# A change to a kernel

A Trainium2 kernel in raw Bass. Each change is traced through the code before it is run; then its result is given, and at the end why.

## The inputs

From the reference program:

~~~python
kernel_name = 'mk_cond_resid_d4_seqx_r8_183e9a'
~~~

The reference program's inputs, by name, type and shape:

~~~text
x: float32 [8, 128, 512]
itok_Bx16_0_63: int32 [8, 16]
itok_B_207_1644: int32 [8]
itok_B_0_4: int32 [8]
itok_B_0_7: int32 [8]
itok_B_2_6: int32 [8]
L0_cond_Wq: float32 [4096, 512]
L0_cond_Wk: float32 [1024, 512]
L0_cond_Wv: float32 [1024, 512]
L0_cond_Wo: float32 [512, 4096]
L0_cond_q_norm_w: float32 [128]
L0_cond_k_norm_w: float32 [128]
L0_cond_k_cache: float32 [64, 32, 8, 128]
L0_cond_v_cache: float32 [64, 32, 8, 128]
L1_cond_weight: float32 [512, 512]
L1_cond_lora_A: float32 [5, 512, 32]
L1_cond_lora_B_w: float32 [512, 32]
L2_cond_W: float32 [512, 512]
L2_cond_Wr: float32 [8, 512]
L2_cond_A: float32 [8, 16, 512]
L2_cond_B: float32 [8, 512, 16]
L3_cond_W_gate: float32 [1376, 512]
L3_cond_W_up: float32 [1376, 512]
L3_cond_W_down: float32 [512, 1376]
L3_cond_A_gate: float32 [1, 16, 16, 512]
L3_cond_B_gate: float32 [1, 16, 1376, 16]
L3_cond_A_up: float32 [1, 16, 16, 512]
L3_cond_B_up: float32 [1, 16, 1376, 16]
L3_cond_A_down: float32 [1, 16, 16, 1376]
L3_cond_B_down: float32 [1, 16, 512, 16]
~~~

## The kernel

This version passes the check below. Parts that the changes do not touch are left out, as marked.

~~~python
from contextlib import ExitStack
import numpy as np
import concourse.bass as bass
from concourse import mybir
F32 = mybir.dt.float32
F32R = mybir.dt.float32r
I32 = mybir.dt.int32
BF16 = mybir.dt.bfloat16
ALU = mybir.AluOpType
ACT = mybir.ActivationFunctionType
P = 128
B, S, HID = 8, 128, 512
D, HQ, HK = 128, 32, 8
REP = HQ // HK
# ... lines 15 to 17 left out
KC = KEYS // P
HALF = KEYS // 2
DC = HID // P
NT = HK * B
# ... lines 22 to 34 left out
LORA1_SCALE = 0.5
E, R2 = 8, 16
LANG_BIAS, LORA2_SCALE = 5.0, 2.0
ER = E * R2
# ... lines 39 to 41 left out
FT = -(-F // P)
FP = FT * P
HB = B // 2
HT = HB * S
QB = HB // 2
NQ = B // QB
F_GATE, F_UP, F_DOWN, F_DOWN_A = 0, DC * P, 2 * DC * P, 2 * DC * P + HID
FW = F_DOWN_A + HB * R3
BY_ROWS = 3 * B + 2
GU, DN, DA = slice(0, F_DOWN), slice(F_DOWN, F_DOWN_A), slice(F_DOWN_A, FW)
def ds(i, n=1):
    return bass.ds(i, n)
def build(nc, t, out):
    ctx = ExitStack()
    with ctx:
        def sb(name, shape, dt=F32, where=ctx):
            return where.enter_context(nc.sbuf_tensor(name, shape, dt))
        def sem(name):
            return ctx.enter_context(nc.semaphore(name))
        ident = sb("ident", [P, P])
        spare = sb("spare", [P, 32])
        acc = sb("acc", [P, B, HID])
        banks = ctx.enter_context(nc.psum_tensor("banks", [P, 8, 512], F32))
# ... lines 65 to 116 left out
        mid = ExitStack()
        w1_raw = sb("w1_raw", [P, DC * HID], where=mid)
        w2_raw = sb("w2_raw", [P, DC * HID], where=mid)
        a1_raw = sb("a1_raw", [P, B, DC, R1], where=mid)
        ra_raw = sb("ra_raw", [P, DC, E + ER], where=mid)
# ... lines 122 to 129 stand in the diff
        above = sb("above", [P, E, E], where=mid)
        equal = sb("equal", [P, E, E], where=mid)
# ... lines 132 to 134 left out
        logits = sb("logits", [P, E], where=mid)
        top = sb("top", [P, 1], where=mid)
        rank = sb("rank", [P, E], where=mid)
        expl = sb("expl", [P, E], where=mid)
        gate = sb("gate", [P, E], where=mid)
        gsum = sb("gsum", [P, 1], where=mid)
# ... lines 141 to 165 stand in the diff
        sb("below_w1", [P, 2 * GW], where=ffn)
        fw_pair = [fw_pair0, sb("fw_pair1", [P, 2 * FW], F32R, where=ffn)]
        fb_rows = [fb_rows0, sb("fb_rows1", [P, 2, 2, P], F32R, where=ffn)]
        td_pair = sb("td_pair", [P, 2, HT], F32R, where=ffn)
        sb("below_w2", [P, GW + 384], where=ffn)
        act_pair = [sb(f"act_pair{i}", [P, 2, HT], F32R, where=ffn) for i in range(2)]
        sig = sb("sig", [P, HT], where=ffn)
        gsig = sb("gsig", [P, HT], where=ffn)
        act_f = sb("act_f", [P, HT], where=ffn)
        ffn.close()
        fw_raw = [w2_raw[:, 0:FW], w1_raw[:, 0:FW]]
# ... lines 177 to 186 stand in the diff
        s_rows = [sem(f"s_rows{i}") for i in range(2)]
        s_trig0, s_trig1, s_trig = sem("s_trig0"), sem("s_trig1"), sem("s_trig")
# ... lines 189 to 221 left out
        masked = sem("masked")
# ... lines 223 to 230 left out
        added = sem("added")
# ... lines 232 to 239 left out
        x1t_done, x1t_hi, x1t_lo = sem("x1t_done"), sem("x1t_hi"), sem("x1t_lo")
        low_done, low_hi, low_lo = sem("low_done"), sem("low_hi"), sem("low_lo")
        y1_done = sem("y1_done")
        x2_done, x2t_done, x2t_hi, x2t_lo = sem("x2_done"), sem("x2t_done"), sem("x2t_hi"), sem("x2t_lo")
        hl_done = sem("hl_done")
        gates = sem("gates")
        exp_done = sem("exp_done")
        hgt_done, hgt_hi, hgt_lo = sem("hgt_done"), sem("hgt_hi"), sem("hgt_lo")
# ... lines 248 to 254 stand in the diff
        fb_hi, fb_lo = sem("fb_hi"), sem("fb_lo")
        dn_hi, dn_lo = sem("dn_hi"), sem("dn_lo")
# ... lines 257 to 259 left out
        tg_done, tg_own, tg_hi, tg_lo = sem("tg_done"), sem("tg_own"), sem("tg_hi"), sem("tg_lo")
# ... lines 261 to 265 left out
        ffn_done, ffn_added = sem("ffn_done"), sem("ffn_added")
# ... lines 267 to 269 left out
        def product(e, dst, lhs, rhs, first, last):
            e.matmul(dst, lhs(0), rhs(0), start=first, stop=False)
            e.matmul(dst, lhs(0), rhs(1), start=False, stop=False)
            return e.matmul(dst, lhs(1), rhs(0), start=False, stop=last)
# ... lines 274 to 282 left out
        def issue_page(e, g, par, j, page, at=0):
            a = PSIZE * (j % 4)
            e.dma_start(kv_raw[a:a + PSIZE, par, j // 4, at:2 * D],
                        t["kv"][ds(g), ds(page), :, at:2 * D].rearrange("g a s n -> s (g a) n")).then_inc(s_kvin[par], 16)
        def load_trig(e, b, length, done):
            e.dma_start(trig[:, b, :], t["trig"][ds(length, S), :]).then_inc(done, 16)
# ... lines 289 to 300 left out
        def _(sp):
            def load_x(n, par):
                sp.dma_start(x_raw[:, par, :], t["xT"][ds(n % B), :, :].rearrange("a p n -> p (a n)")).then_inc(s_xin[par], 16)
            def load_w(m, par):
                sp.dma_start(w_raw[:, par, :], t["w_att"][ds(m), :, :].rearrange("a p n -> p (a n)")).then_inc(s_win[par], 16)
# ... lines 306 to 383 left out
            for b in range(B):
                half, q, bq = b // HB, (b % HB) // QB, b % QB
# ... lines 386 to 390 left out
            for b in range(B):
                rows = slice(b * R3, (b + 1) * R3)
# ... lines 393 to 399 left out
            def load_fw(m, par):
                raw, half, ft = fw_raw[par], m // FT, m % FT
# ... lines 402 to 413 left out
                rows = slice(half * HB * R3, (half + 1) * HB * R3)
# ... lines 415 to 424 left out
        def _(pool):
# ... lines 426 to 516 left out
            def a1_split(b):
                rows = a1_rows[b % 2]
                raw = a1_raw[:, b]
                if b == 0:
                    pool.wait_ge(s_a1, 16 * B)
                    pool.wait_ge(q_done, NT)
                if b >= 2:
                    pool.wait_ge(low_done, b - 1)
                for k in range(3):
                    last = pool.tensor_copy(rows[:, :, k, :], raw)
                last.then_inc(a1_hi, 1)
                pool.wait_ge(a1_hi, b + 1)
                pool.tensor_tensor(rows[:, :, 3, :], raw, rows[:, :, 0, :].bitcast(F32), ALU.subtract).then_inc(a1_lo, 1)
            a1_split(0)
            a1_split(1)
            v_low(NT - 1, 1)
            for c in range(DC):
                w2_low(c)
# ... lines 535 to 543 stand in the diff
                for k in range(3):
                    last = pool.tensor_copy(ga_rows[:, :, :, k, bq, :], ga_raw(bq))
            last.then_inc(ga_hi, 1)
            pool.wait_ge(ga_hi, 1)
            for bq in range(QB):
# ... lines 549 to 556 stand in the diff
                                   ALU.subtract).then_inc(gu_lo, 1)
            def dn_low(m, par):
                pool.wait_ge(dn_hi, m + 1)
                pool.tensor_tensor(fw_pair[par][:, FW:FW + HB * R3], fw_raw[par][:, DA],
# ... lines 561 to 566 left out
            pool.wait_ge(gates, GSTEPS * (B - 2))
# ... lines 568 to 571 left out
        def _(act):
            def copy_q(n):
# ... lines 574 to 577 left out
                act.activation(q_sb[:].rearrange("p h d -> p (h d)"), q_ps, ACT.Copy).then_inc(q_copied, 1)
# ... lines 579 to 583 left out
            def copy_kv(n, par):
# ... lines 585 to 588 left out
                act.activation(kv_raw[:, par, KC - 1, :], misc_ps[:, 0:2 * D], ACT.Copy).then_inc(kv_copied, 1)
                act.wait_ge(kv_copied, n + 1)
                act.activation(squares[:], kv_raw[:, par, KC - 1, 0:D], ACT.Square, accum_out=k_ss[:]).then_inc(k_sq, 1)
            def x_high(n, par):
# ... lines 593 to 595 left out
                act.activation(x_pair[par][:, 0], x_raw[:, par, :].rearrange("p (c n) -> p c n", c=DC),
                               ACT.Copy).then_inc(x_hi, 1)
            def v_high(n, par):
# ... lines 599 to 601 left out
                act.activation(v_pair[par][:, 0], kv_raw[:, par, :, D:2 * D], ACT.Copy).then_inc(v_hi, 1)
            def qt_high(n):
                act.wait_ge(qt_done, n + 1)
                act.activation(qt_pair[:, 0].rearrange("p h n -> p (h n)"), q_ps, ACT.Copy).then_inc(qt_hi, 1)
            def kt_high(n):
                new = slice(CACHE if n >= BY_ROWS else 0, KEYS)
                act.wait_ge(kt_done, n + 2)
                if n >= BY_ROWS:
                    act.wait_ge(s_ktin[n % 2], 16 * ((n - BY_ROWS) // 2 + 1))
                    act.activation(kt_pair[:, 0, 0:CACHE], kt_raw[:, n % 2, :], ACT.Copy).then_inc(kc_hi, 1)
                act.activation(kt_pair[:, 0, new], kt_ps[:, new], ACT.Copy).then_inc(kt_hi, 1)
# ... lines 613 to 637 left out
            def step(n, par, x=True, w=True):
# ... lines 639 to 670 left out
                if n == NT - 2:
                    act.wait_ge(s_b1, 16 * 4)
                    act.activation(b1_rows[:], b1_raw[:], ACT.Copy).then_inc(b1_hi, 1)
            def boot_out_high(j):
                lo, hi = WWO + j * HID, WWO + (j + 1) * HID
                act.wait_ge(s_boot[len(BOOT_COLS)], 16)
                act.activation(w_pair[:, 0, lo:hi], out_raw[:, j, :], ACT.Copy).then_inc(boot_out_hi, 1)
            def boot_high(j):
                lo, hi = BOOT_COLS[j]
                act.wait_ge(s_boot[j], 16)
                act.activation(w_pair[:, 0, lo:hi], boot_raw[:, lo:hi], ACT.Copy).then_inc(boot_hi, 1)
            act.dma_start(first_at[:], t["first_at"]).then_inc(s_page, 16)
            act.dma_start(ident[:], t["ident"]).then_inc(s_const, 16)
            act.wait_ge(added, 1)
# ... lines 685 to 697 left out
            def to_high(dst, src, done, count, hi_sem, scale=1.0):
# ... lines 699 to 716 stand in the diff
                exponent(n, par, 1)
                x1t_high(0)
                low_high(0)
# ... lines 720 to 731 left out
                x1t_high(1)
                pt_high(n, 3)
                x2t_high(0)
# ... lines 735 to 752 stand in the diff
            def gate_up_lora_high(n):
                own_high(tg_rows[n // 2][n % 2][:], tg_own, n + 1, tg_hi)
            def down_lora_high(half):
                own_high(td_pair[:, 0], td_own, half + 1, td_hi)
            def gu_high(m, par):
                act.wait_ge(s_gu[par], 16 * 2 * (m // 2 + 1))
                if m >= 2:
                    act.wait_ge(u_done, m - 1)
# ... lines 761 to 778 stand in the diff
            def dn_high(m, par):
# ... lines 780 to 782 left out
                act.activation(fw_pair[par][:, F_DOWN:FW], fw_raw[par][:, F_DOWN:FW], ACT.Copy).then_inc(dn_hi, 1)
            def sigmoid(m):
                act.wait_ge(g_done, m + 1)
                act.activation(sig[:], g_ps, ACT.Sigmoid).then_inc(sig_done, 1)
# ... lines 787 to 791 left out
            def ff_step(m, par):
# ... lines 793 to 799 stand in the diff
                    dn_high(m - 1, 1 - par)
# ... lines 801 to 807 left out
        def _(dve):
# ... lines 809 to 816 left out
            def q_rotate(n):
# ... lines 818 to 824 left out
                dve.tensor_tensor(q_cos[:, :, h:D], q_cos[:, :, h:D], q_sin[:, :, 0:h], ALU.add).then_inc(q_rot, 1)
            def k_rope(n, par):
# ... lines 827 to 835 left out
                dst = kv_raw[:, par, KC - 1, 0:D]
                dve.tensor_tensor(dst[:, 0:h], k_cos[:, 0:h], k_sin[:, h:D], ALU.subtract)
                dve.tensor_tensor(dst[:, h:D], k_cos[:, h:D], k_sin[:, 0:h], ALU.add).then_inc(k_rot, 1)
            def low(hi_sem, count, pair, src, lo_sem):
                dve.wait_ge(hi_sem, count)
                dve.tensor_tensor(pair[1], src, pair[0].bitcast(F32), ALU.subtract).then_inc(lo_sem, 1)
# ... lines 842 to 878 left out
            def add_attention(n):
# ... lines 880 to 882 left out
                dst = acc[:, ds(n % B), :].rearrange("p a n -> p (a n)")
                dve.tensor_tensor(dst, misc_ps, dst, ALU.add).then_inc(added, 1)
            def make_tabs(b):
# ... lines 886 to 893 left out
                for k in range(2):
                    last = dve.tensor_tensor(
# ... lines 896 to 907 left out
            dve.tensor_tensor(trig_at[:], pos_at[:, 0:1], pos_at[:, 1:2], ALU.add).then_inc(rows_known, 1)
# ... lines 909 to 919 left out
            dve.tensor_scalar(seq_f[:], seq_i[:], -FAR, FAR, ALU.mult, ALU.add).then_inc(seq_done, 1)
# ... lines 921 to 962 left out
            def flat(ap):
# ... lines 964 to 987 stand in the diff
                dve.wait_ge(top_done, b + 1)
                dve.tensor_tensor(logits[:], logits[:], top[:].broadcast_to([P, E]), ALU.subtract).then_inc(gates, 1)
                every = logits[:].unsqueeze(1).broadcast_to([P, E, E])
                own = logits[:].unsqueeze(2).broadcast_to([P, E, E])
                dve.wait_ge(gates, n + 2)
                dve.tensor_tensor(above[:], every, own, ALU.is_gt)
                dve.tensor_tensor(equal[:], every, own, ALU.is_equal).then_inc(gates, 1)
                dve.wait_ge(gates, n + 3)
                dve.tensor_tensor(equal[:], equal[:], lower[:], ALU.mult).then_inc(gates, 1)
                dve.wait_ge(gates, n + 4)
                dve.tensor_tensor(above[:], above[:], equal[:], ALU.add).then_inc(gates, 1)
                dve.wait_ge(gates, n + 5)
                dve.tensor_reduce(rank[:], above[:], mybir.AxisListType.X, ALU.add).then_inc(gates, 1)
                dve.wait_ge(gates, n + 6)
                dve.wait_ge(exp_done, b + 1)
                dve.scalar_tensor_tensor(out=gate[:], in0=rank[:], scalar=1.5, in1=expl[:], op0=ALU.is_lt,
                                         op1=ALU.mult).then_inc(gates, 1)
                dve.wait_ge(gates, n + 7)
                dve.tensor_reduce(gsum[:], gate[:], mybir.AxisListType.X, ALU.add).then_inc(gates, 1)
                dve.wait_ge(gates, n + 8)
                dve.reciprocal(grec[:], gsum[:]).then_inc(gates, 1)
                dve.wait_ge(gates, n + 9)
# ... lines 1010 to 1024 stand in the diff
                mask_min(n, par, 1)
                normalise(n, 0)
                x1t_low(0)
# ... lines 1028 to 1036 left out
                rows = slice(R1, 2 * R1)
                dve.tensor_tensor(b1_rows[rows], b1_raw[rows], b1_rows[rows].bitcast(F32), ALU.subtract).then_inc(b1_lo, 1)
# ... lines 1039 to 1049 left out
                dve.tensor_tensor(lbias[:], experts[:].unsqueeze(1).broadcast_to([P, B, E]),
                                  lang_f[:].unsqueeze(2).broadcast_to([P, B, E]), ALU.is_equal).then_inc(lbias_done, 1)
# ... lines 1052 to 1073 stand in the diff
                    dve.wait_ge(*used)
                dve.tensor_tensor(own_f[:].rearrange("p (q b) n -> p q b n", b=QB),
                                  bank.rearrange("p (q b n) -> p q b n", q=2, b=QB),
                                  own_rows[:, 0:QB].unsqueeze(1).unsqueeze(3).broadcast_to([P, 2, QB, S]),
                                  ALU.mult).then_inc(tg_own, 1)
            def gate_up_lora_low(n):
                dve.wait_ge(tg_hi, n + 1)
                lows = slice(2 * QB * R3, 3 * QB * R3)
                dst = tg_rows[n // 2][n % 2]
                dve.tensor_tensor(dst[lows], own_f[lows].rearrange("p b n -> p (b n)"), dst[lows].bitcast(F32),
                                  ALU.subtract).then_inc(tg_lo, 1)
            def gate_up_lora(n, bank=tg_ps, used=None):
                gate_up_lora_own(n, bank, used)
                gate_up_lora_low(n)
            def fb_low(m, par):
                dve.wait_ge(fb_hi, m + 1)
                lows = slice(QB * R3, 2 * QB * R3)
# ... lines 1091 to 1105 stand in the diff
            def gated(m, par):
                if m:
# ... lines 1108 to 1112 left out
                dve.tensor_tensor(act_f[:], u_ps, gsig[:], ALU.mult).then_inc(act_done, 1)
                low(act_hi, m + 1, [act_pair[par][:, k] for k in range(2)], act_f[:], act_lo)
            def down_lora(half, used):
                dve.wait_ge(td_done, half + 1)
                dve.wait_ge(*used)
                dve.tensor_tensor(own_f[:], t_ps.rearrange("p (b n) -> p b n", b=HB),
                                  own_rows[:, QB:QB + HB].unsqueeze(2).broadcast_to([P, HB, S]),
                                  ALU.mult).then_inc(td_own, 1)
                low(td_hi, half + 1, [td_pair[:, j] for j in range(2)], own_f[:].rearrange("p b n -> p (b n)"), td_lo)
# ... lines 1122 to 1134 stand in the diff
                    fb_low(m, par)
                    gated(m - 1, 1 - par)
            tiles(ff_step, (2, lambda: gate_up_lora(2, used=(tg_lo, 2))), (3, lambda: gate_up_lora(3, used=(tg_lo, 3))),
# ... lines 1138 to 1143 left out
        def _(pe):
# ... lines 1145 to 1156 left out
            def project_kv(n, par):
# ... lines 1158 to 1162 left out
                elif n:
                    pe.wait_ge(added, n - 1)
# ... lines 1165 to 1177 left out
            def transpose_cached_k(n, par):
                pe.wait_ge(*kv_landed(n))
                if not (isinstance(n, int) and n == 0):
                    pe.wait_ge(masked, REP * (n - 1) + 3)
# ... lines 1182 to 1185 left out
            def transpose_new_k(n, par):
                pe.wait_ge(k_rot, n + 1)
                if n >= BY_ROWS:
                    pe.wait_ge(masked, REP * (n - 1) + 3)
                pe.transpose(kt_ps[:, CACHE:KEYS], kv_raw[:, par, KC - 1, 0:D], ident[:]).then_inc(kt_done, 1)
# ... lines 1191 to 1281 left out
            def transpose4(bank, src):
                for c in range(DC):
                    last = pe.transpose(bank[:, c * P:(c + 1) * P], src[:, c * P:(c + 1) * P], ident[:])
                return last
            def linear(dst, xt, w, chunks, stop):
                for c in chunks:
                    last = product(pe, dst, lambda k: xt[:, k, c, :], lambda k: w[:, k, c, :], c == 0,
                                   stop and c == DC - 1)
# ... lines 1290 to 1346 stand in the diff
                transpose_p(n - 1, 3)
                x1_transpose(0)
# ... lines 1349 to 1362 left out
                x2_transpose(0)
                lora1(1)
# ... lines 1365 to 1378 stand in the diff
            def gate_up_lora(half, k, bank=tg_ps):
                pe.wait_ge(ga_lo, 1)
                pe.wait_ge(x3t_lo, HB * (half + 1))
                if half and k:
                    pe.wait_ge(tg_own, 3)
                wide = 4 * QB * R3
                for q in range(2):
                    at = half * HT + q * QB * S
                    for c in range(DC):
                        rows = ga_rows[:, k * NQ + half * 2 + q, c].rearrange("p s b r -> p (s b r)")
                        x = x3t_pair[:, :, c, at:at + QB * S]
                        passes = ((P, 0), (96, 1)) if c < DC - 1 else ((96, 1), (P, 0))
                        for m, j in passes:
                            last = pe.matmul(bank[0:m, q * QB * S:(q + 1) * QB * S], rows[:, 0:m], x[:, j],
# ... lines 1393 to 1418 stand in the diff
                for k, dst, at, sem_read, sem_done in ((0, g_ps, F_GATE, gsig_done, g_done),
                                                       (1, u_ps, F_UP, act_done, u_done)):
# ... lines 1421 to 1427 stand in the diff
                                lambda j: x3t_pair[:, j, c, tokens(half)], c == 0, False)
                    if k == 0:
                        pe.wait_ge(fb_lo, m + 1)
                    if m % FT == 0:
                        pe.wait_ge(tg_lo, 2 * half + k + 1)
# ... lines 1433 to 1437 left out
            def down(m, par):
# ... lines 1439 to 1441 left out
                if m == 0:
                    pe.wait_ge(x3t_lo, B)
                if m == FT:
                    pe.wait_ge(td_own, 1)
                passes = ((P, 0), (HB * R3, 1)) if not stop else ((HB * R3, 1), (P, 0))
                for n, j in passes:
                    last = pe.matmul(t_ps[0:n], fw_pair[par][:, F_DOWN_A:F_DOWN_A + n], act_pair[par][:, j, :],
# ... lines 1449 to 1465 stand in the diff
                    pe.wait_ge(db_lo, 1)
# ... lines 1467 to 1473 stand in the diff
def rope_rows():
    inv = (1.0 / 10000.0 ** (np.arange(0, D, 2, dtype=np.float64) / D)).astype(np.float32)
    pos = np.arange(POS_END - 1 + S, dtype=np.float32)
    angle = (pos[:, None] * inv[None, :]).astype(np.float64)
    return np.concatenate([np.cos(angle), np.sin(angle)], 1).astype(np.float32)
def kernel(**inputs):
# ... lines 1480 to 1522 left out
    arrays.update({
# ... lines 1524 to 1531 left out
        "own": np.concatenate([np.kron(np.tile(np.eye(n), (P // (n * R3), 1)), np.full((R3, 1), LORA3_SCALE))
# ... lines 1533 to 1539 left out
        "fw": np.stack([gate_w, up_w, down_w]),
    })
    nc = _bacc.Bacc("TRN2", target_bir_lowering=False, num_devices=1, dynamic_dma_scratch_size=4096)
# ... lines 1543 to 1549 stand in the diff
~~~

## The check

Each version is built for the chip and then run in the instruction-level simulator with its race detector on. The run must end, and the outputs must be finite and agree with the reference within bounds. A version can fail by a data race, a semaphore race, a deadlock, NaN or inf, wrong values, a read of memory that it has not written, or a refusal by the build. The simulator fills memory that was never written with NaN and refuses most reads of bytes that still belong to an earlier tile. The race detector takes semaphore waits and drains, with what follows from them, as order. Queue order serves between TensorE's matmuls and transposes, except in the row-tile case below; on another engine it does not order a compute instruction's write after an earlier compute instruction's read, whatever the distance. It also counts as data races, when nothing orders them, two engines on one PSUM bank and 32-partition quadrant, reads included; two matmuls from different row tiles of one tiling mode into one bank and quadrant; and two Pool instructions in which different Q7 cores both read or both write the same 16 partitions, the cores being counted from each operand's start partition. A wait on an engine's compute instruction covers its earlier compute instructions. Most reads of SBUF or PSUM bytes last written under another tensor's name are refused, padding included.

## Change 1, to the kernel above

~~~diff
--- before.py
+++ after.py
@@ -122,8 +122,9 @@
         ra_pair = sb("ra_pair", [P, 2, DC, E + ER], F32R, where=mid)
         b2_raw = sb("b2_raw", [P, HID], where=mid)
         low_rows = sb("low_rows", [P, P], F32R, where=mid)
-        hgt_pair = sb("hgt_pair", [P, 2, P], F32R, where=mid)
-        hg = sb("hg", [P, E, R2], where=mid)
+        hg_odd = sb("hg_odd", [P, E, R2], where=mid)
+        sb("fill_h", [P, P], where=mid)
+        hg = [sb("hg", [P, E, R2], where=mid), hg_odd]
         own_rows = sb("own_rows", [P, 32], where=mid)
         lower = sb("lower", [P, E, E], where=mid)
         lbias = sb("lbias", [P, B, E], where=mid)
@@ -141,25 +142,26 @@
         grec = sb("grec", [P, 1], where=mid)
         sb("fill_b", [P, 48], where=mid)
         b2_pair = sb("b2_pair", [P, 2, HID], F32R, where=mid)
-        sb("fill_b2", [P, 1024], where=mid)
+        hgt_pair = sb("hgt_pair", [P, 2, HT], F32R, where=mid)
         w1_pair = sb("w1_pair", [P, 2, DC, HID], F32R, where=mid)
         b1_rows = sb("b1_rows", [P, HID], F32R, where=mid)
         b1_raw = sb("b1_raw", [P, HID], where=mid)
         x1t_pair = sb("x1t_pair", [P, 2, DC, P], F32R, where=mid)
-        x2t_pair0 = sb("x2t_pair0", [P, 2, DC, P], F32R, where=mid)
+        own_f = sb("own_f", [P, HB, S], where=mid)
+        tg_first = sb("tg_first", [P, HT], F32R, where=mid)
         a1_rows = [sb(f"a1_rows{i}", [P, DC, 4, R1], F32R, where=mid) for i in range(2)]
         d_b = sb("d_b", [P, 2, HID], where=mid)
         fb_raw = sb("fb_raw", [P, 2, 2, 2, P], where=mid)
         w2_pair = sb("w2_pair", [P, 2, DC, HID], F32R, where=mid)
+        x2t_pair = sb("x2t_pair", [P, 2, DC, HT], F32R, where=mid)
         x3t_pair = sb("x3t_pair", [P, 2, DC, B * S], F32R, where=mid)
-        x2t_pair = [x2t_pair0, sb("x2t_pair1", [P, 2, DC, P], F32R, where=mid)]
         ga_rows = sb("ga_rows", [P, 2 * NQ, DC, 4, QB, R3], F32R, where=mid)
         gu_a = sb("gu_a", [P, 2, B, DC * R3], where=mid)
         d_a = sb("d_a", [P, FT, BR], where=mid)
-        tg_rows = [[sb(f"tg_rows{i}{k}", [P, HT], F32R, where=mid) for k in range(2)] for i in range(2)]
+        tg_rows = [[tg_first if (i, k) == (0, 0) else sb(f"tg_rows{i}{k}", [P, HT], F32R, where=mid) for k in range(2)]
+                   for i in range(2)]
         fb_rows0 = sb("fb_rows0", [P, 2, 2, P], F32R, where=mid)
         fw_pair0 = sb("fw_pair0", [P, 2 * FW], F32R, where=mid)
-        own_f = sb("own_f", [P, HB, S], where=mid)
         db_pair = sb("db_pair", [P, 2, 2, HID], F32R, where=mid)
         mid.close()
         ffn = ExitStack()
@@ -177,10 +179,19 @@
         def fw_cols(par, k, cols):
             at = k * (FW + HB * R3)
             return fw_pair[par][:, at + cols.start:at + cols.stop]
-        x1t_ps, low_ps, y1_ps, x2t_ps = (banks[:, j, :] for j in (1, 2, 6, 0))
-        hl_ps, hgt_ps, y2_ps, x3t_ps = (banks[:, j, :] for j in (3, 4, 5, 7))
-        ffn_bank = [banks[:, j, :] for j in (0, 3, 4, 5)]
-        t_ps, g_ps, u_ps, tg_ps = (banks[:, j, :] for j in (7, 1, 2, 6))
+        stream = [banks[:, j, :] for j in range(DC)]
+        x1t_ps = [banks[:, 6, :]] * 2 + [banks[:, 4, :]] * (B - 2)
+        low_ps = [banks[:, 6, 0:P]] * 2 + [banks[:, 5, 0:P]] + [banks[:, 7, 0:P]] * (B - 3)
+        y1_ps = [banks[:, 0, :]] + [banks[:, 6, :]] * (B - 1)
+        hl_ps = [banks[:, 4 if b == B - 2 else 5, 0:E + ER] for b in range(B)]
+        hgt_ps = banks[:, 7, P:2 * P]
+        t_ps, g_ps, u_ps, tg_ps = (banks[:, j, :] for j in (5, 4, 7, 6))
+        def row_cols(b):
+            return slice((b % HB) * S, (b % HB + 1) * S)
+        def chunk(o):
+            return slice(o * P, (o + 1) * P)
+        def x2t_cols(b):
+            return banks[:, 0:DC, row_cols(b)]
         s_const = sem("s_const")
         s_seq = sem("s_seq")
         s_page, rows_known = sem("s_page"), sem("rows_known")
@@ -248,7 +259,7 @@
         y2_done = sem("y2_done")
         top_done = sem("top_done")
         GSTEPS = 11
-        x3_done, x3t_done, x3t_hi, x3t_lo = sem("x3_done"), sem("x3t_done"), sem("x3t_hi"), sem("x3t_lo")
+        x3t_hi, x3t_lo, x3_kept = sem("x3t_hi"), sem("x3t_lo"), sem("x3_kept")
         s_gu = [sem(f"s_gu{i}") for i in range(2)]
         s_dn = [sem(f"s_dn{i}") for i in range(2)]
         gu_hi, gu_lo = sem("gu_hi"), sem("gu_lo")
@@ -535,9 +546,10 @@
             pool.wait_ge(ra_hi, 1)
             pool.tensor_tensor(ra_pair[:, 1], ra_raw[:], ra_pair[:, 0].bitcast(F32), ALU.subtract).then_inc(ra_lo, 1)
             a1_split(2)
+            a1_split(3)
             pool.wait_ge(b2_hi, 1)
             pool.tensor_tensor(b2_pair[:, 1], b2_raw[:], b2_pair[:, 0].bitcast(F32), ALU.subtract).then_inc(b2_lo, 1)
-            for b in range(3, 6):
+            for b in range(4, B):
                 a1_split(b)
             pool.wait_ge(s_ffs, 16 * 5 * B)
             for bq in range(QB):
@@ -549,8 +561,6 @@
                 last = pool.tensor_tensor(ga_rows[:, :, :, 3, bq, :], ga_raw(bq), ga_rows[:, :, :, 0, bq, :].bitcast(F32),
                                           ALU.subtract)
             last.then_inc(ga_lo, 1)
-            for b in range(6, B):
-                a1_split(b)
             def gu_low(m, par):
                 pool.wait_ge(gu_hi, m + 1)
                 pool.tensor_tensor(fw_cols(par, 1, GU), fw_raw[par][:, GU], fw_cols(par, 0, GU).bitcast(F32),
@@ -699,18 +709,21 @@
                 act.wait_ge(done, count)
                 act.activation(dst, src, ACT.Copy, scale=scale).then_inc(hi_sem, 1)
             def x1t_high(b):
-                to_high(x1t_pair[:, 0].rearrange("p c n -> p (c n)"), x1t_ps if b else y1_ps, x1t_done, b + 1, x1t_hi)
+                to_high(x1t_pair[:, 0].rearrange("p c n -> p (c n)"), x1t_ps[b], x1t_done, b + 1, x1t_hi)
             def x2t_high(b):
-                to_high(x2t_pair[b % 2][:, 0].rearrange("p c n -> p (c n)"), x2t_ps, x2t_done, b + 1, x2t_hi)
+                to_high(x2t_pair[:, 0, :, row_cols(b)], x2t_cols(b), x2t_done, b + 1, x2t_hi)
             def low_high(b):
-                to_high(low_rows[:], (low_ps if b else y1_ps)[:, 0:P], low_done, b + 1, low_hi, LORA1_SCALE)
+                to_high(low_rows[:], low_ps[b], low_done, b + 1, low_hi, LORA1_SCALE)
             def exponent_gate(b):
                 act.wait_ge(gates, GSTEPS * b + 2)
                 act.activation(expl[:], logits[:], ACT.Exp).then_inc(exp_done, 1)
             def hgt_high(b):
-                to_high(hgt_pair[:, 0], hgt_ps[:, 0:P], hgt_done, b + 1, hgt_hi)
-            def x3t_high(b):
-                to_high(x3t_pair[:, 0, :, ds(b * S, S)], x3t_ps.rearrange("p (c n) -> p c n", c=DC), x3t_done, b + 1, x3t_hi)
+                to_high(hgt_pair[:, 0, row_cols(b)], hgt_ps, hgt_done, b + 1, hgt_hi)
+            def x3t_high(half):
+                for o in range(DC):
+                    n = half * DC + o
+                    to_high(x3t_pair[:, 0, o, ds(half * HT, HT)], stream[o], y2_done, n + 1, x3t_hi)
+                    act.activation(acc[:, n, :], stream[o], ACT.Copy).then_inc(x3_kept, 1)
             def final_step(n, par):
                 pt_high(n - 1, 3)
                 exponent(n, par, 0)
@@ -735,18 +748,16 @@
                 low_high(1)
                 o_high(n)
                 exponent_gate(0)
+                x1t_high(2)
                 to_high(b2_pair[:, 0], b2_raw[:], wo_done, NT, b2_hi)
-                hgt_high(0)
+                low_high(2)
                 x2t_high(1)
-                x1t_high(2)
             def stage(b):
-                exponent_gate(b)
-                x3t_high(b - 1)
+                x1t_high(b + 1)
+                hgt_high(b - 2)
+                exponent_gate(b - 1)
                 low_high(b + 1)
-                hgt_high(b)
-                x2t_high(b + 1)
-                if b + 2 < B:
-                    x1t_high(b + 2)
+                x2t_high(b)
             final_step(NT - 1, 1)
             def own_high(dst, done, n, hi_sem):
                 to_high(dst, own_f[:].rearrange("p b n -> p (b n)"), done, n, hi_sem)
@@ -761,18 +772,37 @@
                 act.activation(fw_cols(par, 0, GU), fw_raw[par][:, GU], ACT.Copy).then_inc(gu_hi, 1)
                 act.wait_ge(s_fbw[par], 16 * (m // 2 + 1))
                 act.activation(fb_rows[par][:], fb_raw[:, par], ACT.Copy).then_inc(fb_hi, 1)
-            for b in range(1, B - 1):
-                if b == B - 3:
-                    gu_high(0, 0)
-                stage(b)
+            stage(2)
+            stage(3)
+            x1t_high(5)
+            hgt_high(2)
+            exponent_gate(3)
+            low_high(5)
+            hgt_high(3)
+            x3t_high(0)
+            x1t_high(6)
+            x2t_high(4)
+            low_high(6)
+            x2t_high(5)
+            x1t_high(7)
+            exponent_gate(4)
+            low_high(7)
+            x2t_high(6)
+            gu_high(0, 0)
+            hgt_high(4)
+            exponent_gate(5)
+            x2t_high(7)
+            exponent_gate(6)
             gate_up_lora_high(0)
-            exponent_gate(B - 1)
+            hgt_high(5)
+            exponent_gate(7)
             act.activation(spare[:, 0:1], spare[:, 2:3], ACT.Sigmoid)
-            x3t_high(B - 2)
+            hgt_high(6)
+            hgt_high(7)
             act.wait_ge(y1_done, B)
             gu_high(1, 1)
+            x3t_high(1)
             gate_up_lora_high(1)
-            hgt_high(B - 1)
             def down_b_high():
                 act.wait_ge(s_ffs, 16 * 5 * B)
                 act.activation(db_pair[:, 0], d_b[:], ACT.Copy).then_inc(db_hi, 1)
@@ -793,7 +823,6 @@
                 if m == 1:
                     sigmoid(0)
                     dn_high(0, 0)
-                    x3t_high(B - 1)
                     act_high(0, 0)
                 else:
                     gu_high(m, par)
@@ -964,24 +993,21 @@
                 return ap.rearrange("p c n -> p (c n)")
             steps(step)
             def x1t_low(b):
-                low(x1t_hi, b + 1, [flat(x1t_pair[:, k]) for k in range(2)], x1t_ps if b else y1_ps, x1t_lo)
+                low(x1t_hi, b + 1, [flat(x1t_pair[:, k]) for k in range(2)], x1t_ps[b], x1t_lo)
             def lora1_low(b):
                 dve.wait_ge(low_hi, b + 1)
                 rows = slice(2 * R1, 3 * R1)
-                dve.scalar_tensor_tensor(out=low_rows[rows], in0=(low_ps if b else y1_ps)[rows, 0:P], scalar=LORA1_SCALE,
+                dve.scalar_tensor_tensor(out=low_rows[rows], in0=low_ps[b][rows], scalar=LORA1_SCALE,
                                          in1=low_rows[rows].bitcast(F32), op0=ALU.mult,
                                          op1=ALU.subtract).then_inc(low_lo, 1)
-            def residual(b, bank, done, end):
-                dve.wait_ge(done, b + 1)
-                dve.tensor_tensor(acc[:, b, :], bank, acc[:, b, :], ALU.add).then_inc(end, 1)
             def end_a(b):
-                residual(b, y1_ps, y1_done, x2_done)
-            def end_b(b):
-                residual(b, y2_ps, y2_done, x3_done)
+                dve.wait_ge(y1_done, b + 1)
+                dve.tensor_tensor(acc[:, b, :], y1_ps[b], acc[:, b, :], ALU.add).then_inc(x2_done, 1)
             def gating(b):
                 n = GSTEPS * b
+                hl = hl_ps[b]
                 dve.wait_ge(hl_done, b + 1)
-                dve.scalar_tensor_tensor(out=logits[:], in0=lbias[:, b, :], scalar=LANG_BIAS, in1=hl_ps[:, 0:E],
+                dve.scalar_tensor_tensor(out=logits[:], in0=lbias[:, b, :], scalar=LANG_BIAS, in1=hl[:, 0:E],
                                          op0=ALU.mult, op1=ALU.add).then_inc(gates, 1)
                 dve.wait_ge(gates, n + 1)
                 dve.tensor_reduce(top[:], logits[:], mybir.AxisListType.X, ALU.max).then_inc(top_done, 1)
@@ -1010,15 +1036,19 @@
                 dve.scalar_tensor_tensor(out=gate[:], in0=gate[:], scalar=LORA2_SCALE, in1=grec[:].broadcast_to([P, E]),
                                          op0=ALU.mult, op1=ALU.mult).then_inc(gates, 1)
                 dve.wait_ge(gates, n + 10)
-                dve.tensor_tensor(hg[:], hl_ps[:, E:E + ER].rearrange("p (e r) -> p e r", e=E),
+                if b >= 2:
+                    dve.wait_ge(hgt_done, b - 1)
+                dve.tensor_tensor(hg[b % 2][:], hl[:, E:E + ER].rearrange("p (e r) -> p e r", e=E),
                                   gate[:].unsqueeze(2).broadcast_to([P, E, R2]), ALU.mult).then_inc(gates, 1)
             def x2t_low(b):
-                low(x2t_hi, b + 1, [flat(x2t_pair[b % 2][:, k]) for k in range(2)], x2t_ps, x2t_lo)
+                low(x2t_hi, b + 1, [x2t_pair[:, k, :, row_cols(b)] for k in range(2)], x2t_cols(b), x2t_lo)
             def hgt_low(b):
-                low(hgt_hi, b + 1, [hgt_pair[:, k] for k in range(2)], hgt_ps[:, 0:P], hgt_lo)
-            def x3t_low(b):
-                low(x3t_hi, b + 1, [x3t_pair[:, k, :, ds(b * S, S)] for k in range(2)],
-                    x3t_ps.rearrange("p (c n) -> p c n", c=DC), x3t_lo)
+                low(hgt_hi, b + 1, [hgt_pair[:, k, row_cols(b)] for k in range(2)], hgt_ps, hgt_lo)
+            def x3t_low(half):
+                for o in range(DC):
+                    dve.wait_ge(x3_kept, half * DC + o + 1)
+                    low(x3t_hi, half * DC + o + 1, [x3t_pair[:, k, o, ds(half * HT, HT)] for k in range(2)],
+                        stream[o], x3t_lo)
             def final_step(n, par):
                 mask_min(n, par, 0)
                 pt_low(n - 1, 3)
@@ -1052,22 +1082,18 @@
                 o_low(n)
                 dve.wait_ge(lbias_done, 1)
                 gating(0)
+                x1t_low(2)
+                end_a(1)
                 add_attention(n)
-                end_a(1)
-                hgt_low(0)
+                lora1_low(2)
                 x2t_low(1)
-                end_b(0)
-                x1t_low(2)
             def stage(b):
-                gating(b)
+                x1t_low(b + 1)
+                hgt_low(b - 2)
+                end_a(b)
+                gating(b - 1)
                 lora1_low(b + 1)
-                x3t_low(b - 1)
-                end_a(b + 1)
-                hgt_low(b)
-                x2t_low(b + 1)
-                end_b(b)
-                if b + 2 < B:
-                    x1t_low(b + 2)
+                x2t_low(b)
             def gate_up_lora_own(n, bank=tg_ps, used=None):
                 dve.wait_ge(tg_done, n + 1)
                 if used:
@@ -1091,15 +1117,39 @@
                 dve.tensor_tensor(fb_rows[par][lows], fb_raw[lows, par], fb_rows[par][lows].bitcast(F32),
                                   ALU.subtract).then_inc(fb_lo, 1)
             final_step(NT - 1, 1)
-            for b in range(1, B - 1):
-                stage(b)
+            stage(2)
+            stage(3)
+            x1t_low(5)
+            hgt_low(2)
+            end_a(4)
+            gating(3)
+            lora1_low(5)
+            hgt_low(3)
+            x3t_low(0)
+            x1t_low(6)
+            end_a(5)
+            x2t_low(4)
+            lora1_low(6)
+            x2t_low(5)
+            x1t_low(7)
+            end_a(6)
+            gating(4)
+            lora1_low(7)
+            x2t_low(6)
+            end_a(7)
+            hgt_low(4)
+            gating(5)
+            x2t_low(7)
+            gate_up_lora_own(0)
+            gating(6)
+            gate_up_lora_low(0)
+            hgt_low(5)
+            gating(7)
+            hgt_low(6)
             fb_low(0, 0)
-            gate_up_lora(0)
-            gating(B - 1)
-            x3t_low(B - 2)
-            gate_up_lora_own(1, u_ps, (tg_lo, 1))
-            hgt_low(B - 1)
-            gate_up_lora_low(1)
+            hgt_low(7)
+            x3t_low(1)
+            gate_up_lora(1, u_ps, (tg_lo, 1))
             def gate_sigmoid(m):
                 dve.wait_ge(sig_done, m + 1)
                 dve.tensor_tensor(gsig[:], g_ps, sig[:], ALU.mult).then_inc(gsig_done, 1)
@@ -1122,13 +1172,11 @@
             def add_ffn(half):
                 for b in range(half * HB, (half + 1) * HB):
                     dve.wait_ge(ffn_done, b + 1)
-                    dve.tensor_tensor(acc[:, b, :], ffn_bank[b % HB], acc[:, b, :], ALU.add).then_inc(ffn_added, 1)
+                    dve.tensor_tensor(acc[:, b, :], stream[b % DC], acc[:, b, :], ALU.add).then_inc(ffn_added, 1)
             def down_b_low():
                 low(db_hi, 1, [db_pair[:, k] for k in range(2)], d_b[:], db_lo)
-            end_b(B - 1)
             gate_sigmoid(0)
             fb_low(1, 1)
-            x3t_low(B - 1)
             gated(0, 0)
             def ff_step(m, par):
                 if m > 1:
@@ -1290,57 +1338,82 @@
                 return last
             def x1_transpose(b):
                 pe.wait_ge(added, NT - B + b + 2)
-                if b == 1:
-                    pe.wait_ge(masked, REP * NT - 1)
-                transpose4(x1t_ps if b else y1_ps, acc[:, b, :]).then_inc(x1t_done, 1)
+                transpose4(x1t_ps[b], acc[:, b, :]).then_inc(x1t_done, 1)
             def lora1(b):
                 pe.wait_ge(x1t_lo, b + 1)
                 pe.wait_ge(a1_lo, b + 1)
-                if b == 1:
-                    pe.wait_ge(masked, REP * NT)
-                bank = low_ps if b else y1_ps
+                if b == 2:
+                    pe.wait_ge(gates, GSTEPS)
+                elif b > 2:
+                    pe.wait_ge(hgt_lo, min(b - 2, HB))
                 for c in range(DC):
                     rows = a1_rows[b % 2][:, c].rearrange("p k r -> p (k r)")
                     for m, j in ((P, 0), (3 * R1, 1)) if c < DC - 1 else ((3 * R1, 1), (P, 0)):
-                        last = pe.matmul(bank[0:m, 0:P], rows[:, 0:m], x1t_pair[:, j, c, :],
+                        last = pe.matmul(low_ps[b][0:m], rows[:, 0:m], x1t_pair[:, j, c, :],
                                          start=(c, j) == (0, 0), stop=(c, j) == (DC - 1, 0))
                 last.then_inc(low_done, 1)
             def block1(b, chunks=range(DC)):
                 if b == 0 and chunks[0] == 0:
-                    pe.wait_ge(low_lo, 1)
+                    pe.wait_ge(masked, REP * NT - 1)
                     pe.wait_ge(w1_lo, DC)
                 if b == 1:
-                    pe.wait_ge(x2_done, 1)
-                linear(y1_ps, x1t_pair, w1_pair, chunks, False)
+                    pe.wait_ge(low_lo, 2)
+                elif b:
+                    pe.wait_ge(x2_done, b)
+                linear(y1_ps[b], x1t_pair, w1_pair, chunks, False)
             def block1_lora(b):
                 pe.wait_ge(low_lo, b + 1)
                 if b == 0:
                     pe.wait_ge(b1_lo, 1)
-                pe.matmul(y1_ps, low_rows[:], b1_rows[:], start=False, stop=True).then_inc(y1_done, 1)
+                pe.matmul(y1_ps[b], low_rows[:], b1_rows[:], start=False, stop=True).then_inc(y1_done, 1)
             def x2_transpose(b):
                 pe.wait_ge(x2_done, b + 1)
-                transpose4(x2t_ps, acc[:, b, :]).then_inc(x2t_done, 1)
+                if b == 0:
+                    pe.wait_ge(masked, REP * NT)
+                if b == HB:
+                    pe.wait_ge(x3t_lo, DC)
+                elif b:
+                    pe.wait_ge(x2t_lo, b)
+                for c in range(DC):
+                    last = pe.matmul(stream[c][:, row_cols(b)], acc[:, b, chunk(c)], ident[:], is_transpose=True,
+                                     start=b % HB == 0, stop=True, skip_group_check=b % HB > 0)
+                last.then_inc(x2t_done, 1)
             def router(b):
                 pe.wait_ge(x2t_lo, b + 1)
                 if b == 0:
                     pe.wait_ge(ra_lo, 1)
-                linear(hl_ps[:, 0:E + ER], x2t_pair[b % 2], ra_pair, range(DC), True).then_inc(hl_done, 1)
+                if b == B - 2:
+                    pe.wait_ge(x1t_lo, B)
+                elif b:
+                    pe.wait_ge(gates, GSTEPS * (B - 2 if b == B - 1 else b))
+                xt = x2t_pair[:, :, :, row_cols(b)]
+                linear(hl_ps[b], xt, ra_pair, range(DC), True).then_inc(hl_done, 1)
             def hg_transpose(b):
                 pe.wait_ge(gates, GSTEPS * b + GSTEPS)
-                pe.transpose(hgt_ps[:, 0:P], hg[:].rearrange("p e r -> p (e r)"), ident[:]).then_inc(hgt_done, 1)
-            def block2(b, chunks):
                 if b == 0:
+                    pe.wait_ge(added, NT + 1)
+                else:
+                    pe.wait_ge(hgt_lo, b)
+                if b == HB - 1:
+                    pe.wait_ge(low_lo, B - 2)
+                pe.transpose(hgt_ps, hg[b % 2][:].rearrange("p e r -> p (e r)"), ident[:]).then_inc(hgt_done, 1)
+            def onto(dst, lhs, rhs):
+                for j, k in ((0, 0), (0, 1), (1, 0)):
+                    last = pe.matmul(dst, lhs(j), rhs(k), start=False, stop=True, skip_group_check=True)
+                return last
+            def block2(half, outs):
+                if half == 0 and outs[0] == 0:
                     pe.wait_ge(w2_lo, DC)
-                linear(y2_ps, x2t_pair[b % 2], w2_pair, chunks, False)
-            def block2_lora(b):
-                pe.wait_ge(hgt_lo, b + 1)
-                if b == 0:
+                pe.wait_ge(x2t_lo, HB * (half + 1))
+                for o in outs:
+                    for c in range(DC):
+                        onto(stream[o], lambda k: w2_pair[:, k, c, chunk(o)], lambda k: x2t_pair[:, k, c, :])
+            def block2_lora(half):
+                pe.wait_ge(hgt_lo, HB * (half + 1))
+                if half == 0:
                     pe.wait_ge(b2_lo, 1)
-                product(pe, y2_ps, lambda k: hgt_pair[:, k, :], lambda k: b2_pair[:, k, :],
-                        False, True).then_inc(y2_done, 1)
-            def x3_transpose(b):
-                pe.wait_ge(x3_done, b + 1)
-                transpose4(x3t_ps, acc[:, b, :]).then_inc(x3t_done, 1)
+                for o in range(DC):
+                    onto(stream[o], lambda k: b2_pair[:, k, chunk(o)], lambda k: hgt_pair[:, k, :]).then_inc(y2_done, 1)
             def final_step(n, par):
                 scores(n, 0)
                 scores(n, 1)
@@ -1365,14 +1438,11 @@
                 values(n, par, False)
                 router(0)
                 block1(1)
+                x1_transpose(2)
+                block1_lora(1)
                 project_out(n, 0, 3 * REP)
-                block1_lora(1)
-                hg_transpose(0)
-                block2(0, range(0, 2))
+                lora1(2)
                 x2_transpose(1)
-                block2(0, range(2, DC))
-                block2_lora(0)
-                x1_transpose(2)
             final_step(NT - 1, 1)
             def tokens(half):
                 return slice(half * HT, (half + 1) * HT)
@@ -1393,26 +1463,53 @@
                                              start=(c, j) == (0, 0), stop=(c, j) == (DC - 1, 0))
                 last.then_inc(tg_done, 1)
             def stage(b):
-                router(b)
-                x3_transpose(b - 1)
+                block1(b)
+                x1_transpose(b + 1)
+                block1_lora(b)
+                hg_transpose(b - 2)
+                router(b - 1)
                 lora1(b + 1)
-                block1(b + 1)
-                block1_lora(b + 1)
-                hg_transpose(b)
-                block2(b, range(0, 2))
-                x2_transpose(b + 1)
-                block2(b, range(2, DC))
-                block2_lora(b)
-                if b + 2 < B:
-                    x1_transpose(b + 2)
-            for b in range(1, B - 1):
-                stage(b)
+                x2_transpose(b)
+            stage(2)
+            stage(3)
+            block1(4)
+            x1_transpose(5)
+            block1_lora(4)
+            hg_transpose(2)
+            router(3)
+            lora1(5)
+            block2(0, range(0, 3))
+            hg_transpose(3)
+            block2(0, range(3, DC))
+            block2_lora(0)
+            block1(5)
+            x1_transpose(6)
+            block1_lora(5)
+            x2_transpose(4)
+            lora1(6)
+            block1(6)
+            x2_transpose(5)
+            x1_transpose(7)
+            block1_lora(6)
+            router(4)
+            lora1(7)
+            x2_transpose(6)
+            block1(7)
+            block1_lora(7)
+            hg_transpose(4)
+            router(5)
+            x2_transpose(7)
             gate_up_lora(0, 0)
-            router(B - 1)
-            x3_transpose(B - 2)
+            router(6)
+            router(7)
+            hg_transpose(5)
+            block2(1, range(0, 1))
+            hg_transpose(6)
+            block2(1, range(1, 3))
+            hg_transpose(7)
+            block2(1, range(3, DC))
+            block2_lora(1)
             gate_up_lora(0, 1, u_ps)
-            block2(B - 1, range(DC))
-            hg_transpose(B - 1)
             def gate_up(m, par):
                 half = m // FT
                 pe.wait_ge(gu_lo, m + 1)
@@ -1421,7 +1518,6 @@
                     if m:
                         pe.wait_ge(sem_read, m)
                     elif k:
-                        block2_lora(B - 1)
                         pe.wait_ge(tg_own, 2)
                     for c in range(DC):
                         product(pe, dst, lambda j: fw_cols(par, j, slice(at + c * P, at + (c + 1) * P)),
@@ -1449,17 +1545,17 @@
                                      start=start and j == 0, stop=stop and j == 0)
                 if stop:
                     last.then_inc(td_done, 1)
-                for j in range(HB):
+                for o in range(DC):
                     if m == FT:
-                        pe.wait_ge(ffn_added, j + 1)
-                    last = product(pe, ffn_bank[j], lambda k: act_pair[par][:, k, j * S:(j + 1) * S],
-                                   lambda k: fw_cols(par, k, DN), start, False)
+                        pe.wait_ge(ffn_added, o + 1)
+                    last = product(pe, stream[o], lambda k: fw_cols(par, k, slice(F_DOWN + o * P, F_DOWN + (o + 1) * P)),
+                                   lambda k: act_pair[par][:, k, :], start, False)
                 last.then_inc(down_done, 1)
             def down_lora(half):
                 pe.wait_ge(td_lo, half + 1)
-                for j in range(HB):
-                    product(pe, ffn_bank[j], lambda k: td_pair[:, k, j * S:(j + 1) * S],
-                            lambda k: db_pair[:, k, half, :], False, True).then_inc(ffn_done, 1)
+                for o in range(DC):
+                    product(pe, stream[o], lambda k: db_pair[:, k, half, chunk(o)], lambda k: td_pair[:, k, :],
+                            False, True).then_inc(ffn_done, 1)
             def ff_step(m, par):
                 gate_up(m, par)
                 if m == FT + 1:
@@ -1467,7 +1563,6 @@
                     down_lora(0)
                 down(m - 1, 1 - par)
             gate_up(0, 0)
-            x3_transpose(B - 1)
             tiles(ff_step, (1, lambda: gate_up_lora(1, 0)), (2, lambda: gate_up_lora(1, 1)))
             down(2 * FT - 1, 1)
             down_lora(1)
@@ -1543,7 +1638,8 @@
     arrays = {k: np.ascontiguousarray(v) for k, v in arrays.items()}
     t = {k: nc.dram_tensor(f"in_{k}", v.shape, mybir.dt.from_np(v.dtype), kind="ExternalInput").ap()
          for k, v in arrays.items()}
-    out = nc.dram_tensor("out_x", (B, S, HID), F32, kind="ExternalOutput").ap()
+    out = nc.dram_tensor("out_x", (B // HB * DC, P, HT), F32, kind="ExternalOutput").ap()
     build(nc, t, out)
     r = _run(nc, [{f"in_{k}": v for k, v in arrays.items()}], core_ids=[0])
-    return r.results[0]["out_x"]
+    y = np.asarray(r.results[0]["out_x"]).reshape(B // HB, DC, P, HB, S)
+    return np.ascontiguousarray(y.transpose(0, 3, 4, 1, 2).reshape(B, S, HID))
~~~

### Trace

1. Hunks in order.
- SBUF: `hgt_pair` becomes [2, HT] where `fill_b2` was. `hg` gets two buffers. `own_f` and `tg_first` take `x2t_pair0`'s place. One `x2t_pair` [2, DC, HT] sits below `x3t_pair`.
- PSUM: `stream` is banks 0-3. x1t is 6, 6, then 4. low is 6, 6, 5, then 7. y1 is 0, then 6. hl is 5, with 4 for b=6. hgt is bank 7 columns 128:256. t, g, u, tg are 5, 4, 7, 6.
- Semaphores: `x3_done` and `x3t_done` go, `x3_kept` comes.
- Pool: `a1_split` order.
- ACT, DVE, PE: new schedules, block 2 transposed and accumulated onto x2 in `stream`, FFN transposed.
- Host: output shape and final transpose.

2. SBUF offsets, in floats. `hg_odd` 128 + `fill_h` 128 replace `hgt_pair` 256, so `hg` stays put. `hgt_pair` 2*512 = 1024 replaces `fill_b2` 1024. `own_f` 512 + `tg_first` 512 replace `x2t_pair0` 1024. Hence `w1_pair` and `w2_pair` keep their places, and the overlay through `below_w1` and `below_w2` is unmoved. Does anything in `ffn` land on `own_f`? From `w1_pair`'s start, `fw_pair1` (3200), `fb_rows1` (512) and `td_pair` (1024) end at 4736, while `own_f` begins at 4096+512+512+1024 = 6144. `act_pair` plus three HT buffers need 3584, inside `w2_pair`'s 4096. That fits if `below_w2` still ends at `w2_pair`, and nothing moved it.

3. The end of `mid` grows by 4096-1024-512-512 = 2048 floats, 8 KiB. GW, F and lines 65 to 116 are left out, so the total cannot be formed. `x2t_pair` now lies where `x3t_pair` began and is written in the final attention step. Which attention buffer was there is left out too. Both remain open risks.

4. Accumulation bits. `x2_transpose(0)` writes four banks with `start=b % HB == 0`, clearing each bank and setting columns 0:128. b=1..3 use start False on clear columns, so they overwrite. The Trainium skill's PSUM page says an fp32 transpose sets its bits, so `onto(..., start=False)` adds to x2. Every column of the bank is written before `block2(0, ...)`, which waits `x2t_lo` 4. b=4 clears again. Operands: `w2_pair[:, k, c, chunk(o)]` as stationary gives M=128 outputs, and moving N=512 is one bank.

5. Stream readers. `x2_transpose(b)` waits `x2t_lo` b, and `x2t_low` follows `x2t_hi`, so both readers are done. At b=4, `x3t_lo` 4 covers them: DVE waits `x3_kept` and `x3t_hi` before reading bank o. Could the ACT copy into `acc[:, n, :]` overwrite live rows? It follows `y2_done`, after all transposes of that half. `down(0)` waits `x3t_lo` 8, and `add_ffn` reads `acc` after DVE's `x3_kept` waits.

6. Bank 7. `project_out` appears to use it: `hg_transpose(0)` waits `added` NT+1. `lora1(3)` waits `hgt_lo` 1. `hg_transpose(1)` follows `block1_lora(3)`, which waits `low_lo` 4. `lora1(5)` waits `hgt_lo` 3. `hg_transpose(3)` explicitly waits `low_lo` 6. `lora1(6)` and `lora1(7)` wait `hgt_lo` 4, and `hg_transpose(4)` follows `low_lo` 8. `gate_up_lora(0, 1, u_ps)` follows `hgt_lo` 8.

7. Bank 5. `lora1(2)` waits `gates` 11, so `gating(0)` has read hl. `router(1)` follows `block1_lora(2)`, which waits `low_lo` 3. Later routers wait GSTEPS*b. `router(7)` waits 66, the end of `gating(5)`, the previous user of bank 5. `t_ps` is used after `hg_transpose(7)`, at `gates` 88.

8. Banks 4 and 6. `lora1(b)` waits `x1t_lo` before the next `x1_transpose`. `router(6)` waits `x1t_lo` 8. g_ps comes after `gates` 77. y1 in bank 6: `block1(b)` waits `x2_done` b, b=1 waits `low_lo` 2, and tg follows `x2_transpose(7)` at `x2_done` 8. Is `x1_transpose(1)` in bank 6 safe against the readers of `low_ps[0]`? Its place is in lines 1349 to 1362. `block1_lora(0)` waits `low_lo` 1, which protects it if that comes first. This is not visible.

9. Early banks 0-3: `block1(0)` waits `masked` REP*NT-1, and `x2_transpose(0)` waits REP*NT. The old code used the same counts for banks 1 and 2, consistent with two score pairs. `router(0)` in bank 5 comes after `values`. Any hidden occupant of 4 or 5 cannot be shown.

10. Is there a cycle? Stage 2 on PE: block1(2) on x2_done 2, x1T(3), low_lo 3, gates 11, router(1), lora1(3), x2T(2). ACT runs x1t3, hgt0, exp1, low3, x2t2. DVE runs x1t3, hgt0, end_a2, gating1, low3, x2t2. All agree.
Middle: PE runs x2T(4), lora1(6), block1(6), x2T(5), x1T(7), router(4), lora1(7), x2T(6). ACT runs x2t4, low6, x2t5, x1t7, exp4, low7, x2t6. DVE has end_a(6) before gating(4). All compatible.
Tail: gate_up_lora(0,0) precedes router(6). DVE takes own(0), then gating(6). ACT takes exp(6), then tg high, and DVE low(0) follows gating(6). hgT5, hgT6, hgT7 match hgt high and low, with gating(7) between 5 and 6. `x3t_high(1)` comes after `gu_high(1, 1)`, which waits only on DMA.

11. Pool: `a1_split(3)` needs `low_done` 2, ahead of b2. b2 needs `wo_done`, which PE reaches without b2. `a1_split(7)` needs `low_done` 6. `ga_lo` follows, before it is needed at gate_up_lora(0,0).

12. Reuse of SBUF. `x1t_high(b+1)` follows `x1_transpose(b+1)`, which is after block1(b). `hg[b % 2]` waits `hgt_done` b-1. hgt and x2t columns for 4..7 are rewritten after block2_lora(0). `fw_pair1` waits `y1_done` B. `own_f` is first rewritten only at `tg_lo` 1.

13. Output: `acc` slot half*4+o holds [channel, token]. The host reshapes to (2, 4, P, 4, S) and transposes (0,3,4,1,2), giving batch, token, chunk, channel. Down and LoRA operands are swapped consistently, and `stream[b % DC]` matches.

14. No printed line fails. The riskiest new access is the `low_ps`/`hgt_ps` sharing of bank 7, closed by `pe.wait_ge(low_lo, B - 2)` and `pe.wait_ge(hgt_lo, min(b - 2, HB))`. The residual risk is `x2t_pair`'s new address in the last attention step, and space. The forecast is a pass.

Verdict before the run: it passes the check (chance of passing: 71 in 100).

### Result

The version passed the check. It also gave the right result on a Trainium2 chip.

## Why change 1 passed

A near version failed with a data race:

~~~text
RaceCondition: Single-core race (core 0)
WRITE(hg) without proper synchronization with prior op READ(hg) which is PE instruction #6945, but this WRITE is only synchronized with PE instructions through #6932.
Prior Instruction I-28660 :  PE Matmult wait:S[hgt_lo]>=5 out=[dt.float32@banks_set+3712:[[4096, 128], [1, 128]]] in=[dt.float32@ident_set:[[128, 128], [1, 128]], dt.float32@hg_set:[[128, 128], [1, 128]]] start_tensor_calc=True stop_tensor_calc=True is_transpose=True tile_size=(128, 128) tile_position=(0, 0)  update:S[hgt_done]++1
[cut]
~~~

From that version to this one:

~~~diff
--- before.py
+++ after.py
@@ -123,6 +123,7 @@
         b2_raw = sb("b2_raw", [P, HID], where=mid)
         low_rows = sb("low_rows", [P, P], F32R, where=mid)
-        sb("fill_h", [P, 2 * P], where=mid)
-        hg = sb("hg", [P, E, R2], where=mid)
+        hg_odd = sb("hg_odd", [P, E, R2], where=mid)
+        sb("fill_h", [P, P], where=mid)
+        hg = [sb("hg", [P, E, R2], where=mid), hg_odd]
         own_rows = sb("own_rows", [P, 32], where=mid)
         lower = sb("lower", [P, E, E], where=mid)
@@ -1036,5 +1037,7 @@
                                          op0=ALU.mult, op1=ALU.mult).then_inc(gates, 1)
                 dve.wait_ge(gates, n + 10)
-                dve.tensor_tensor(hg[:], hl[:, E:E + ER].rearrange("p (e r) -> p e r", e=E),
+                if b >= 2:
+                    dve.wait_ge(hgt_done, b - 1)
+                dve.tensor_tensor(hg[b % 2][:], hl[:, E:E + ER].rearrange("p (e r) -> p e r", e=E),
                                   gate[:].unsqueeze(2).broadcast_to([P, E, R2]), ALU.mult).then_inc(gates, 1)
             def x2t_low(b):
@@ -1394,5 +1397,5 @@
                 if b == HB - 1:
                     pe.wait_ge(low_lo, B - 2)
-                pe.transpose(hgt_ps, hg[:].rearrange("p e r -> p (e r)"), ident[:]).then_inc(hgt_done, 1)
+                pe.transpose(hgt_ps, hg[b % 2][:].rearrange("p e r -> p (e r)"), ident[:]).then_inc(hgt_done, 1)
             def onto(dst, lhs, rhs):
                 for j, k in ((0, 0), (0, 1), (1, 0)):
~~~

The easiest break is `gating(b)` on DVE overwriting gated rows that PE has not yet transposed. PE issues `router(6)`, `router(7)`, then `hg_transpose(5)`. `gating(6)` starts once `hl_done` reaches 7, which `router(6)` supplies, so nothing in its waits covers `hg_transpose(5)`.

With a single `hg`, its last write races that read. The message names this pair: a PE transpose waiting `hgt_lo` >= 5, which is b = 5. Its output offset 3712 is 7*512 + 128, bank 7 columns from P. The write was synchronized only through PE #6932, while the read is #6945. The printed part of the message gives no id for the writer, but the order leaves only `gating(6)`: `hg_transpose(5)` waits for `gating(5)`, and `gating(7)` comes after `hgt_low(5)` on DVE, which follows that transpose. The gap of 13 fits the 12 matmuls of `router(7)` and the transpose itself.

Here `gating(6)` writes `hg[0]`, last read by `hg_transpose(4)`. `dve.wait_ge(hgt_done, b - 1)` waits for 5, the increment of exactly that transpose. `gating(7)` writes `hg[1]` and waits for 6, `hg_transpose(5)`. For b = 0 and 1 each buffer gets its first gated rows, so no transpose has yet read it.

The deciding rule comes from the message and the code: a write on one engine needs a semaphore path from the other engine's earlier read. The Trainium skill's architecture page likewise says that engines synchronize only through semaphores.

The trace in hindsight. The forecast was right. The deciding fact is in step 12: "`hg[b % 2]` waits `hgt_done` b-1". It is correct, though given without counts: `gating(6)` waits for 5 and `gating(7)` for 6, the transposes of b = 4 and 5. Step 14 named the sharing of bank 7 as riskiest instead; its two waits recount correctly.

Steps 3, 8 and 9 left doubts on left-out lines: the space total, what lay at the address of `x2t_pair` before, the place of `x1_transpose(1)`, and hidden users of banks 4 and 5. The build and the race detector's pass settle these for the checker; the chip run shows a right result. Step 6's "`project_out` appears to use it" was a guess.

To carry over. When a software pipeline is reordered so that a producer on one engine can run ahead of its reader on another, match each overwrite with the semaphore count of the last read of that same buffer, recounting for the double-buffered index in the irregular tail.
